# A change to a kernel

A Trainium2 kernel in raw Bass. Each change is traced through the code before it is run; then its result is given, and at the end why.

## The inputs

From the reference program:

~~~python
kernel_name = 'mk_sandwich_d1_jaxref_r8_2a0493'
~~~

The reference program's inputs, by name, type and shape:

~~~text
L0_attn_x: float32 [4, 512, 256]
L0_attn_Wq: float32 [2048, 256]
L0_attn_Wkv: float32 [256, 256]
L0_attn_Wkvh: float32 [32, 256]
L0_attn_Wg: float32 [32, 256]
L0_attn_Wout: float32 [256, 2048]
L0_ffn_router: float32 [256, 8]
L0_ffn_w_up_gate: float32 [8, 256, 352]
L0_ffn_w_down: float32 [8, 176, 256]
L0_ffn_shared_w_up_gate: float32 [256, 1408]
L0_ffn_shared_w_down: float32 [704, 256]
~~~

## The kernel

This version passes the check below. Parts that the changes do not touch are left out, as marked.

~~~python
from contextlib import ExitStack
import numpy as np
import concourse.bass as bass
from concourse import mybir
F32 = mybir.dt.float32
F32R = mybir.dt.float32r
BF16 = mybir.dt.bfloat16
U32 = mybir.dt.uint32
ALU = mybir.AluOpType
ACT = mybir.ActivationFunctionType
AX = mybir.AxisListType
P = 128
EPS = 1e-5
# ... lines 14 to 23 left out
def decoder_layer(nc, x, wq, w0, wout, cos_t, sin_t, ident, causal, before, iota8,
                  router, w_up, w_dn, sw_up, sw_dn, out, dims):
    B, SEQ, H, D, E, NE, NS, CAP, HID, SHID = dims
    T = B * SEQ
    TILES = T // P
    TPB = SEQ // P
    EO = E // P
# ... lines 31 to 33 left out
    SCALE = float(1.0 / np.sqrt(D))
    WCH = 4
# ... lines 36 to 56 left out
    kvh_dram = nc.dram_tensor("kvh_rows", [B * 2 * H, SEQ], F32).ap()
# ... lines 58 to 60 left out
    x_v = x.rearrange("(b t p) e -> b p t e", p=P, t=TPB)
    out_v = out.rearrange("(b t p) e -> b p t e", p=P, t=TPB)
    with ExitStack() as ctx:
        def sem(name):
            return ctx.enter_context(nc.semaphore(name))
        ps = [ctx.enter_context(nc.psum_tensor(f"ps{i}", [P, 512], F32)) for i in range(8)]
# ... lines 67 to 71 left out
        KB = 1024
        SLAB = 207 * KB
        ctx.enter_context(nc.sbuf_tensor("slab", [P, SLAB // 4], F32))
        def place(name, at, shape, dt=F32):
            return nc.alloc_sbuf_tensor_at(name, [P] + list(shape), dt, offset=slab0 + at)
        X_AT, XT_HI, XT_LO, Y_AT = 0, 16 * KB, 32 * KB, 48 * KB
        R1 = 64 * KB
        R2 = R1 + 40 * KB
        PT_AT = R2 + 72 * KB
        ROPE = PT_AT + 10 * KB
        SW0 = ROPE + 4 * KB
        small_at = [SW0 + EO * 2 * PART[0] * 4]
        def small(name, shape, dt=F32):
            size = int(np.prod(shape)) * (2 if dt == BF16 else 4)
            at = small_at[0]
            small_at[0] += -(-size // 32) * 32
            assert small_at[0] <= SLAB
            return place(name, at, shape, dt)
        x_sb = place("x_sb", X_AT, [TILES, E])
        xt_hi = place("xt_hi", XT_HI, [EO, T], F32R)
        xt_lo = place("xt_lo", XT_LO, [EO, T], F32R)
        y_back = place("y_back", XT_HI, [EO, T])
        y_sb = place("y_sb", Y_AT, [TILES, E])
        q_sw = place("q_sw", Y_AT, [SEQ])
        q_cos = place("q_cos", Y_AT + 2 * KB, [SEQ])
# ... lines 97 to 102 stand in the diff
        kt = place("kt", R1 + 32 * KB, [T])
        wo_hi = place("wo_hi", R2, [H, E], F32R)
        wo_lo = place("wo_lo", R2 + 16 * KB, [H, E], F32R)
        wo_raw = place("wo_raw", R2 + 16 * KB, [H, E])
        vp = place("vp", R2 + 32 * KB, [TILES, D])
        q_lo = place("q_lo", R2 + 40 * KB, [2, SEQ], F32R)
        k_lo = place("k_lo", R2 + 44 * KB, [2, SEQ], F32R)
        prob = place("prob", R2 + 48 * KB, [2, PACKED])
        inv_row = place("inv_row", R2 + 58 * KB, [2, SEQ])
        o_t = place("o_t", R2 + 62 * KB, [SEQ])
        o_hi = place("o_hi", R2 + 64 * KB, [2, SEQ], F32R)
        o_lo = place("o_lo", R2 + 68 * KB, [2, SEQ], F32R)
# ... lines 115 to 128 stand in the diff
        after = [R1 + 20 * KB]
# ... lines 130 to 176 left out
        id_f = small("id_f", [P])
        causal_row = small("causal_row", [SEQ])
        zeros = small("zeros", [E])
        vcol = small("vcol", [TPB, B * H])
        stats = small("stats", [TILES, 6])
        mv = small("mv", [TILES, 2])
# ... lines 183 to 188 stand in the diff
        rt_hi, rt_lo = (small(n, [EO, 32], F32R) for n in ("rt_hi", "rt_lo"))
        before_b, ones_b = (small(n, [P], BF16) for n in ("before_b", "ones_b"))
        iota_sb = small("iota_sb", [NE])
# ... lines 192 to 195 left out
        gap, egap, den = (small(n, [TILES]) for n in ("gap", "egap", "den"))
        cw, pos, keep = (small(n, [2, TILES]) for n in ("cw", "pos", "keep"))
        at_in, at_out = (small(n, [2, TILES], U32) for n in ("at_in", "at_out"))
# ... lines 199 to 210 stand in the diff
        gate_psum, gate_copied, v_psum = sem("gate_psum"), sem("gate_copied"), sem("v_psum")
        v_ready = sem("v_ready")
        f_ready, hc_ready, vcol_psum, vcol_ready = sem("f_ready"), sem("hc_ready"), sem("vcol_psum"), sem("vcol_ready")
        wq_hi_ready, wq_ready, wo_hi_ready, wo_ready = (
            sem("wq_hi_ready"), sem("wq_ready"), sem("wo_hi_ready"), sem("wo_ready"))
        q_psum, q_swapped, q_cos_ready, q_sin_ready, q_sum_ready, q_hi_ready, q_ready = (
            sem("q_psum"), sem("q_swapped"), sem("q_cos_ready"), sem("q_sin_ready"), sem("q_sum_ready"),
            sem("q_hi_ready"), sem("q_ready"))
        kh_scaled, kh_hi_ready, kh_ready = sem("kh_scaled"), sem("kh_hi_ready"), sem("kh_ready")
# ... lines 220 to 251 left out
        def tok(b):
            return slice(b * SEQ, (b + 1) * SEQ)
        def head(i):
            return i % H
        def batch(i):
            return i // H
# ... lines 258 to 261 left out
        def wq_part(h):
            return h // WCH if h < WQ_FIRST else h - WQ_FIRST + 2
        def wq_head(i):
            return i + WQ_FIRST if i + WQ_FIRST < H else None
# ... lines 266 to 272 left out
        def xg_src(bank):
            return ps[2][:, 0:EO * P].rearrange("p (o n) -> p o n", o=EO) if bank == 2 else ps[bank][:]
# ... lines 275 to 284 stand in the diff
        LOGIT_BANKS = [(4, 5, 3), (6,)]
# ... lines 286 to 295 left out
        def three_pass(pe, psum, w_hi, w_lo, m_hi, m_lo):
            for o in range(EO):
                for j, (w, m) in enumerate(((w_hi, m_hi), (w_hi, m_lo), (w_lo, m_hi))):
                    last = pe.matmul(psum, w(o), m(o), start=(o == 0 and j == 0),
                                     stop=(o == EO - 1 and j == 2))
            return last
# ... lines 302 to 310 stand in the diff
            sp.dma_start(iota_sb[:], iota8).then_inc(consts_in, 16)
            sp.dma_start(rt_raw[:], router).then_inc(consts_in, 16)
            sp.dma_start(before_f[:], before).then_inc(consts_in, 16)
            for c in range(1, WC):
                sp.dma_start(wq_raw[:, c * WCH:(c + 1) * WCH, :].rearrange("p h (o d) -> p h o d", o=EO),
                             wq[c * WCH:(c + 1) * WCH].rearrange("h p o d -> p h o d")).then_inc(wq_in[c], 16)
                if c == 1:
                    for d in range(WC):
# ... lines 319 to 325 stand in the diff
                    sp.wait_ge(kh_ready, i - 1)
                row = batch(i) * 2 * H + head(i)
                sp.dma_start(kh_row[:, i % 2, :], kvh_dram[row:row + 1, :].to_broadcast([P, SEQ])) \
                    .then_inc(kh_row_in[i % 2], 16)
# ... lines 330 to 340 left out
            def load_shared(part):
                for n, a, at, p_, a2, at2, w in RUNS:
                    if p_ == part:
                        wide, wide2 = min(P, SHID - a * P), SHW[part][a2]
                        src = sw_up[n][:, :, 2 * P * a:2 * P * a + 2 * wide].rearrange("p o (k w) -> p o k w", k=2)
# ... lines 346 to 358 stand in the diff
                    if i == 4:
                        sp.wait_ge(zeros_made, 1)
# ... lines 361 to 401 left out
            for t0, t1 in LAST_LN:
                b = t0 // TPB
                if b < B - 1:
                    sp.wait_ge(out_ready["pool"], t1)
                else:
                    sp.wait_ge(out_ready["dve"], t1 - (B - 1) * TPB)
                sp.dma_start(out_v[b, :, t0 - b * TPB:t1 - b * TPB, :], y_sb[:, t0:t1, :]).then_inc(stored, 16)
# ... lines 409 to 440 stand in the diff
                         wq_raw[:, h0:h1, :].rearrange("p h n -> p (h n)")).then_inc(wq_hi_ready, 1)
# ... lines 442 to 473 stand in the diff
                for k in groups:
                    tiles = S_BANKS[k]
# ... lines 476 to 484 left out
            def first_turned(i):
# ... lines 486 to 488 left out
                col = batch(i) * H + head(i)
# ... lines 490 to 501 stand in the diff
            def head_of_output(i):
# ... lines 503 to 505 left out
                act.copy(o_hi[:, i % 2, :], o_t[:]).then_inc(o_hi_ready, 1)
# ... lines 507 to 522 left out
            def logits_copied(g):
                act.wait_ge(logit_psum, g + 1)
# ... lines 525 to 544 stand in the diff
            for i in range(UNITS):
                if i + 3 < UNITS:
                    swap_q(i + 3)
# ... lines 548 to 553 stand in the diff
                    turned_head(0)
# ... lines 555 to 620 left out
            for n, (t0, t1) in enumerate(LAST_LN):
# ... lines 622 to 626 left out
                for t in range(t0, t1):
                    act.activation(y_sb[:, t, :], y_sb[:, t, :], ACT.Identity, scale=rstd[:, t:t + 1],
                                   bias=out_shift[:, t:t + 1]).then_inc(out_normed, 1)
        @block.tensor
        def _(pe):
# ... lines 632 to 642 stand in the diff
                return three_pass(pe, psum, lambda o: w0_hi[:, o, cols], lambda o: w0_lo[:, o, cols],
                                  lambda o: xt_hi[:, o, tok(b)], lambda o: xt_lo[:, o, tok(b)])
            def gates(b):
# ... lines 646 to 680 stand in the diff
                    pe.wait_ge(q_cos_ready, i)
# ... lines 682 to 688 left out
            def scores(i, groups=range(3)):
# ... lines 690 to 692 left out
                for k in groups:
                    tiles = S_BANKS[k]
                    if i:
                        pe.wait_ge(exp_ready, 3 * (i - 1) + (k + 1))
                    for nt in tiles:
# ... lines 698 to 706 stand in the diff
                for k in groups:
                    if k == 0 and i:
# ... lines 709 to 714 stand in the diff
                        bank, at = pt_slot(mt)
                        for nt in range(mt, NT):
                            src = ROW_AT[nt] + mt * P
# ... lines 718 to 773 left out
            def positions(g):
                pe.wait_ge(chosen_ready, g + 1)
                ts = group_tiles(g)
                dst = ps[TOKEN_BANK[g]][:, POS_AT:POS_AT + (ts.stop - ts.start) * NE]
# ... lines 778 to 797 stand in the diff
                if i + 2 < UNITS:
# ... lines 799 to 801 left out
                    scores(i + 2, [2])
# ... lines 803 to 808 stand in the diff
                    queries(i + 4)
# ... lines 810 to 923 left out
        def _(dve):
            count = [0]
            def done(ins):
                count[0] += 1
                ins.then_inc(dve_c, 1)
                dve.wait_ge(dve_c, count[0])
# ... lines 930 to 933 left out
            for m in (same_expert, same_expert2):
# ... lines 935 to 1003 stand in the diff
            def maxima(i, groups=range(3)):
# ... lines 1005 to 1012 left out
            def rest_turned(i):
# ... lines 1014 to 1016 left out
                for k in (1, 2):
                    dve.wait_ge(pt_psum, 3 * i + (k + 1))
                    for mt in PT_BANKS[k]:
                        bank, at = pt_slot(mt)
                        w = SEQ - mt * P
                        ins = dve.tensor_scalar(pt[:, i % 2, COL_AT[mt]:COL_AT[mt] + w], ps_pt[bank][:, at:at + w],
# ... lines 1023 to 1029 stand in the diff
                dve.wait_ge(o_psum, i + 1)
                dve.wait_ge(inv_row_in[i % 2], 16 * (i // 2 + 1))
# ... lines 1032 to 1034 left out
            def inverses(i):
                dve.wait_ge(exp_ready, 3 * i + 3)
                if i >= 2:
                    dve.wait_ge(inv_stored[i % 2], 16 * (i // 2))
# ... lines 1039 to 1048 stand in the diff
                    .then_inc(wo_ready, 1)
            def take_back(b):
                dve.wait_ge(proj_psum, H * (b + 1))
# ... lines 1052 to 1082 left out
            def rest_of_turned(b):
                for o in range(EO):
                    dve.wait_ge(xt2_hi, b * EO + o + 1)
                    dve.tensor_tensor(xt_lo[:, o, tok(b)], ps[turn_bank(b, o)][:], xt_hi[:, o, tok(b)].bitcast(F32),
                                      ALU.subtract).then_inc(xt2_lo, 1)
            def split_shared(n):
                sw_hi, sw_lo = sw_hl[n]
                dve.wait_ge(sw_in, 16 * EO * RUNS_IN[n])
# ... lines 1091 to 1106 stand in the diff
            for i in range(UNITS):
                if i + 1 < UNITS:
                    inverses(i + 1)
                for b in range(B - 1):
# ... lines 1111 to 1118 left out
                        normalize_y(b, n - 3)
                    if n == 8:
# ... lines 1121 to 1128 stand in the diff
                    cos_q(i + 3)
                rest_turned(i)
# ... lines 1131 to 1141 left out
            def choose(g):
# ... lines 1143 to 1153 left out
                ins = dve.tensor_tensor(gap[:, ts], top[:, ts, 1], top[:, ts, 0], ALU.subtract)
# ... lines 1155 to 1158 left out
                for k in range(2):
                    ins = dve.tensor_tensor(oh[:, k, ts, :], iota_sb[:].unsqueeze(1).to_broadcast([P, nt, NE]),
# ... lines 1161 to 1166 left out
                if g:
                    done(ins)
                    last = group_w[g - 1] - 1
                    ins = dve.tensor_tensor(counts[g][:], counts[g][:],
                                            counts[g - 1][:, :, last:last + 1].to_broadcast([P, NE, nt]), ALU.add)
                ins.then_inc(chosen_ready, 1)
            def find_slots(g):
# ... lines 1174 to 1179 left out
                for k in range(2):
                    ins = dve.tensor_tensor(pos_oh[:, k, ts, :], oh[:, k, ts, :], pos_sb[:, ts, :], ALU.mult)
# ... lines 1182 to 1309 left out
            for t in range((B - 1) * TPB, TILES):
                dve.wait_ge(out_normed, t + 1)
                dve.tensor_tensor(y_sb[:, t, :], x_sb[:, t, :], y_sb[:, t, :], ALU.add).then_inc(out_ready["dve"], 1)
# ... lines 1313 to 1321 stand in the diff
                hs = slice(h0, h1)
                pool.tensor_tensor(wq_lo[:, hs, :, :].rearrange("p h o d -> p (h o d)"),
# ... lines 1324 to 1353 stand in the diff
                pool.wait_ge(kh_row_in[i % 2], 16 * (i // 2 + 1))
                pool.tensor_tensor(kh_row[:, i % 2, :], kt[:, tok(batch(i))], kh_row[:, i % 2, :], ALU.mult) \
                    .then_inc(kh_scaled, 1)
            def rest_of_output(i):
                pool.wait_ge(o_hi_ready, i + 1)
                pool.tensor_tensor(o_lo[:, i % 2, :], o_t[:], o_hi[:, i % 2, :].bitcast(F32), ALU.subtract) \
                    .then_inc(o_lo_ready, 1)
            def add_y(b, half):
                pool.wait_ge(y_n_ready, TPB * b + 2 * half + 2)
                t0 = b * TPB + 2 * half
                xs = x_sb[:, t0:t0 + 2, :].rearrange("p t e -> p (t e)")
                pool.tensor_tensor(xs, xs, y_back[:, half, tok(b)], ALU.add).then_inc(x2_ready, 1)
            def inverse_std2(b, k):
# ... lines 1367 to 1386 stand in the diff
                if i + 3 < UNITS:
                    scale_keys(i + 3)
                    sin_q(i + 3)
                    rotate(i + 3)
                for b in range(B - 1):
# ... lines 1392 to 1394 left out
                    if n == 5 or n == 7:
# ... lines 1396 to 1401 stand in the diff
            pool.wait_ge(slots_cleared, 8 * 16)
# ... lines 1403 to 1444 left out
def kernel(**inputs):
# ... lines 1446 to 1449 left out
    x, wq, wkv, wkvh, wg, wout, router, w_ug, w_dn, sw_ug, sw_dn = (_np.asarray(inputs[n]) for n in (
        "L0_attn_x", "L0_attn_Wq", "L0_attn_Wkv", "L0_attn_Wkvh", "L0_attn_Wg", "L0_attn_Wout", "L0_ffn_router",
        "L0_ffn_w_up_gate", "L0_ffn_w_down", "L0_ffn_shared_w_up_gate", "L0_ffn_shared_w_down"))
    B, SEQ, E = x.shape
    D = wkv.shape[0] // 2
    H = wq.shape[0] // D
    NE, HID = w_dn.shape[:2]
    J = sw_dn.shape[0]
    NS = 2
    EO = E // 128
    CAP = int(_np.ceil(B * SEQ * 2 / NE * 1.25))
# ... lines 1461 to 1469 left out
    tiles = [(i, min(128, SHID - i)) for i in range(0, SHID, 128)]
# ... lines 1471 to 1477 left out
    w0 = _np.concatenate([wkv.T, wkvh.T, wg.T, pad], axis=1)
# ... lines 1479 to 1507 left out
~~~

## The check

Each version is built for the chip and then run in the instruction-level simulator with its race detector on. The run must end, and the outputs must be finite and agree with the reference within bounds. A version can fail by a data race, a semaphore race, a deadlock, NaN or inf, wrong values, a read of memory that it has not written, or a refusal by the build. The simulator fills memory that was never written with NaN and refuses most reads of bytes that still belong to an earlier tile. The race detector takes semaphore waits and drains, with what follows from them, as order. Queue order serves between TensorE's matmuls and transposes, except in the row-tile case below; on another engine it does not order a compute instruction's write after an earlier compute instruction's read, whatever the distance. It also counts as data races, when nothing orders them, two engines on one PSUM bank and 32-partition quadrant, reads included; two matmuls from different row tiles of one tiling mode into one bank and quadrant; and two Pool instructions in which different Q7 cores both read or both write the same 16 partitions, the cores being counted from each operand's start partition. A wait on an engine's compute instruction covers its earlier compute instructions. Most reads of SBUF or PSUM bytes last written under another tensor's name are refused, padding included.

## Change 1, to the kernel above

~~~diff
--- before.py
+++ after.py
@@ -97,6 +97,9 @@
         kh_row = place("kh_row", Y_AT + 4 * KB, [2, SEQ])
         q_hi = place("q_hi", Y_AT + 8 * KB, [2, SEQ], F32R)
         k_hi = place("k_hi", Y_AT + 12 * KB, [2, SEQ], F32R)
+        PLAIN = 2
+        q_rot = place("q_rot", Y_AT + 8 * KB, [PLAIN, SEQ])
+        kh = place("kh", Y_AT + 12 * KB, [PLAIN, SEQ])
         wq_hi = place("wq_hi", R1, [H, EO, D], F32R)
         wq_lo = place("wq_lo", R1 + 16 * KB, [H, EO, D], F32R)
         wq_raw = place("wq_raw", R1 + 16 * KB, [H, EO * D])
@@ -115,14 +118,17 @@
         pt = place("pt", PT_AT, [2, PACKED])
         rope_sb = place("rope_sb", ROPE, [2 * SEQ])
         cos_sb, sin_sb = rope_sb[:, 0:SEQ], rope_sb[:, SEQ:2 * SEQ]
-        xn = place("xn", R2 + 48 * KB, [2, TPB, E])
-        f_t, kvh_t, fcum_t, hc_t, ones_t = (
-            place(n, R2 + 56 * KB + k * 2 * KB, [SEQ])[:, :] for k, n in enumerate(("f_t", "kvh_t", "fcum_t", "hc_t", "ones_t")))
+        xn = place("xn", R1 + 8 * KB, [2, TPB, E])
+        w0_hi = place("w0_hi", R2 + 2 * KB, [EO, 3 * P], F32R)
+        w0_lo = place("w0_lo", R2 + 5 * KB, [EO, 3 * P], F32R)
+        f_t, fcum_t, kvh_t, hc_t = (
+            place(n, R2 + 8 * KB + k * 2 * KB, [SEQ])[:, :] for k, n in enumerate(("f_t", "fcum_t", "kvh_t", "hc_t")))
+        ones_t = place("ones_t", SW0, [SEQ])[:, :]
+        k_sw = place("k_sw", R2 + 42 * KB, [SEQ])
+        k_cos = place("k_cos", R2 + 46 * KB, [SEQ])
         causal_f = place("causal_f", R2 + 66 * KB, [P])
         before_f = place("before_f", R2 + 66 * KB + 512, [P])
         w0_raw = place("w0_raw", R2 + 67 * KB, [EO, 3 * P])
-        w0_hi = place("w0_hi", PT_AT, [EO, 3 * P], F32R)
-        w0_lo = place("w0_lo", PT_AT + 5 * KB, [EO, 3 * P], F32R)
         xn2 = place("xn2", R1, [TILES, E])
         GR = 20
         got = place("got", R1, [GR, E])
@@ -183,6 +189,7 @@
         eps_sb = small("eps_sb", [1])
         std, rstd, shift, var_eps = (small(n, [TILES]) for n in ("std", "rstd", "shift", "var_eps"))
         neg_half = small("neg_half", [TPB])
+        neg_mean = small("neg_mean", [TILES])
         neg_max, row_sum = (small(n, [2, NT]) for n in ("neg_max", "row_sum"))
         row_inv, inv_t = (small(n, [2, NT, SQ]) for n in ("row_inv", "inv_t"))
         rt_raw = small("rt_raw", [EO, 32])
@@ -199,12 +206,14 @@
         id_in, rope_in, consts_in, w0_in = sem("id_in"), sem("rope_in"), sem("consts_in"), sem("w0_in")
         wq_in, wo_in = ([sem(f"{n}{c}") for c in range(WC)] for n in ("wq_in", "wo_in"))
         x_in = [sem(f"x_in{b}") for b in range(B)]
+        x_in_rest = sem("x_in_rest")
         kh_row_in = [sem(f"kh_row_in{r}") for r in range(2)]
         kvh_stored = sem("kvh_stored")
         dve_c = sem("dve_c")
         w0_hi_ready, w0_split, rt_hi_ready, consts_made = (
             sem("w0_hi_ready"), sem("w0_split"), sem("rt_hi_ready"), sem("consts_made"))
         var_ready, std_ready, xn_ready = sem("var_ready"), sem("std_ready"), sem("xn_ready")
+        rstd_ready, xshift_ready = sem("rstd_ready"), sem("xshift_ready")
         xt_psum, xt_hi_ready, xt_lo_ready = sem("xt_psum"), sem("xt_hi_ready"), sem("xt_lo_ready")
         k_psum, k_swapped, k_cos_ready, k_sin_ready, kt_ready = (
             sem("k_psum"), sem("k_swapped"), sem("k_cos_ready"), sem("k_sin_ready"), sem("kt_ready"))
@@ -275,10 +284,9 @@
         def xg_dst(buf, o):
             return buf[:, :, XG_W:CAP] if o is None else buf[:, o, 0:XG_W]
         YO_BANKS = [(0, 2), (2, 2), (4, 1)]
-        def first_turn_bank(b, o):
-            return ((4, 5), (6, 1))[b % 2][o]
-        def gate_bank(b):
-            return 2 + b % 2
+        TURN_BANKS = [(4, 5), (6, 3), (7, 4), (4, 5)]
+        GATE_BANK, KEY_BANK, VALUE_BANK = [2, 4, 5, 6], [1, 5, 6, 7], [7, 6, 7, 4]
+        FACTOR_STEP = 5
         def turn_bank(b, o):
             return (1 if b < B - 1 else 0) + o
         GROUPS = [tuple(range(B - 1)), (B - 1,)]
@@ -302,9 +310,9 @@
         block = ctx.enter_context(nc.Block())
         @block.sync
         def _(sp):
-            sp.dma_start(x_sb[:, 0:TPB, :], x_v[0]).then_inc(x_in[0], 16)
+            sp.dma_start(x_sb[:, 0:2, :], x_v[0, :, 0:2, :]).then_inc(x_in[0], 16)
+            sp.dma_start(w0_raw[:], w0).then_inc(w0_in, 16)
             sp.dma_start(id_f[:], ident).then_inc(id_in, 16)
-            sp.dma_start(w0_raw[:], w0).then_inc(w0_in, 16)
             for b in range(1, B):
                 sp.dma_start(x_sb[:, b * TPB:(b + 1) * TPB, :], x_v[b]).then_inc(x_in[b], 16)
             sp.dma_start(causal_f[:], causal).then_inc(consts_in, 16)
@@ -319,7 +327,7 @@
                         sp.dma_start(wo_raw[:, d * WCH:(d + 1) * WCH, :],
                                      wout[d * WCH:(d + 1) * WCH].rearrange("h d e -> d h e")).then_inc(wo_in[d], 16)
             sp.wait_ge(hc_ready, 1)
-            sp.dma_start(kvh_dram, hc_t).then_inc(kvh_stored, 16)
+            sp.dma_start(kvh_dram[0:2 * H, :], hc_t[0:2 * H, :]).then_inc(kvh_stored, 16)
             sp.wait_ge(kvh_stored, 16)
             def load_kh_row(i):
                 if i >= 2:
@@ -346,13 +354,18 @@
                         dst = sw_raw[part][:, :, 2 * P * a2:2 * P * a2 + 2 * wide2].rearrange("p o (k w) -> p o k w", k=2)
                         for o in range(EO):
                             sp.dma_start(dst[:, o, :, at2:at2 + w], src[:, o, :, at:at + w]).then_inc(sw_in, 16)
-            load_shared(0)
             for i in range(2, 5):
                 load_kh_row(i)
                 if i == 3:
                     spread_inverse(0)
             spread_inverse(1)
             for i in range(UNITS):
+                if i == FACTOR_STEP - 1:
+                    sp.wait_ge(hc_ready, 2)
+                    sp.dma_start(kvh_dram[2 * H:, :], hc_t[2 * H:, :]).then_inc(kvh_stored, 16)
+                if i == FACTOR_STEP:
+                    sp.wait_ge(kvh_stored, 32)
+                    load_shared(0)
                 if i + 5 < UNITS:
                     load_kh_row(i + 5)
                 if 4 <= i < 12:
@@ -409,32 +422,41 @@
             sp.wait_ge(stored, 16 * len(LAST_LN))
         @block.scalar
         def _(act):
+            act.dma_start(x_sb[:, 2:TPB, :], x_v[0, :, 2:TPB, :]).then_inc(x_in_rest, 16)
+            act.dma_start(wq_raw[:, 0:WCH, :].rearrange("p h (o d) -> p h o d", o=EO),
+                          wq[0:WCH].rearrange("h p o d -> p h o d")).then_inc(wq_in[0], 16)
             act.dma_start(cos_sb, cos_t).then_inc(rope_in, 16)
             act.dma_start(sin_sb, sin_t).then_inc(rope_in, 16)
-            act.dma_start(wq_raw[:, 0:WCH, :].rearrange("p h (o d) -> p h o d", o=EO),
-                          wq[0:WCH].rearrange("h p o d -> p h o d")).then_inc(wq_in[0], 16)
-            def std_of(b):
-                act.wait_ge(var_ready, (b + 1) * TPB)
-                act.activation(std[:, b * TPB:(b + 1) * TPB], mv[:, b * TPB:(b + 1) * TPB, 1], ACT.Sqrt,
-                               bias=eps_sb[:, 0:1]).then_inc(std_ready, 1)
+            def std_of_first():
+                act.wait_ge(var_ready, 1)
+                act.activation(std[:, 0:TPB], mv[:, 0:TPB, 1], ACT.Sqrt, bias=eps_sb[:, 0:1]).then_inc(std_ready, 1)
+            def normalize_x(b):
+                act.wait_ge(xshift_ready, b)
+                if b >= 2:
+                    act.wait_ge(xt_psum, (b - 1) * EO)
+                for t in range(TPB):
+                    g = b * TPB + t
+                    act.activation(xn[:, b % 2, t, :], x_sb[:, g, :], ACT.Identity, scale=rstd[:, g:g + 1],
+                                   bias=shift[:, g:g + 1]).then_inc(xn_ready, 1)
             def head_of(b):
                 for o in range(EO):
                     act.wait_ge(xt_psum, b * EO + o + 1)
-                    act.copy(xt_hi[:, o, tok(b)], ps[first_turn_bank(b, o)][:]).then_inc(xt_hi_ready, 1)
+                    act.copy(xt_hi[:, o, tok(b)], ps[TURN_BANKS[b][o]][:]).then_inc(xt_hi_ready, 1)
             def gates_of(b):
                 act.wait_ge(gate_psum, b + 1)
-                rows, src = slice(2 * H * b, 2 * H * (b + 1)), ps[gate_bank(b)]
-                act.copy(kvh_t[rows, :], src[0:2 * H, :])
-                act.copy(f_t[rows, :], src[2 * H:4 * H, :]).then_inc(gate_copied, 1)
+                rows, src = slice(2 * H * b, 2 * H * (b + 1)), ps[GATE_BANK[b]]
+                if b:
+                    act.copy(kvh_t[rows, :], src[0:2 * H, :])
+                act.activation(f_t[rows, :], src[2 * H:4 * H, :], ACT.Exp, scale=-1.0).then_inc(gate_copied, 1)
             def swapped_keys(b):
                 act.wait_ge(k_psum, b + 1)
                 if b:
                     act.wait_ge(kt_ready, b)
-                act.mul(q_sw[0:64, :], ps[0][64:128, :], -SCALE)
-                act.mul(q_sw[64:128, :], ps[0][0:64, :], -SCALE).then_inc(k_swapped, 1)
+                act.mul(k_sw[0:64, :], ps[KEY_BANK[b]][64:128, :], -SCALE)
+                act.mul(k_sw[64:128, :], ps[KEY_BANK[b]][0:64, :], -SCALE).then_inc(k_swapped, 1)
             def values_of(b):
                 act.wait_ge(v_psum, b + 1)
-                act.copy(vp[:, b * TPB:(b + 1) * TPB, :], ps[7][:]).then_inc(v_ready, 1)
+                act.copy(vp[:, b * TPB:(b + 1) * TPB, :], ps[VALUE_BANK[b]][:]).then_inc(v_ready, 1)
             def head_of_wq(h0, h1):
                 act.wait_ge(wq_in[h0 // WCH], 16)
                 act.copy(wq_hi[:, h0:h1, :, :].rearrange("p h o d -> p (h o d)"),
@@ -442,32 +464,10 @@
             def head_of_wo(h):
                 act.wait_ge(wo_in[h // WCH], 16)
                 act.copy(wo_hi[:, h, :], wo_raw[:, h, :]).then_inc(wo_hi_ready, 1)
-            std_of(0)
-            head_of(0)
-            std_of(1)
-            gates_of(0)
-            head_of(1)
-            std_of(2)
-            swapped_keys(0)
-            head_of(2)
-            values_of(0)
-            std_of(3)
-            gates_of(1)
-            swapped_keys(1)
-            head_of(3)
-            gates_of(2)
-            values_of(1)
-            head_of_wq(0, WCH)
-            gates_of(3)
-            swapped_keys(2)
-            act.wait_ge(gate_copied, B)
-            act.activation(f_t, f_t, ACT.Sigmoid).then_inc(f_ready, 1)
-            values_of(2)
-            swapped_keys(3)
-            head_of_wq(WCH, 2 * WCH)
             def swap_q(i):
                 act.wait_ge(q_psum, i + 1)
-                act.wait_ge(q_ready, i) if i else act.wait_ge(kt_ready, B)
+                if i:
+                    act.wait_ge(q_ready, i)
                 act.copy(q_sw[0:64, :], ps_qo[64:128, :])
                 act.copy(q_sw[64:128, :], ps_qo[0:64, :]).then_inc(q_swapped, 1)
             def exps(i, groups=range(3)):
@@ -490,12 +490,12 @@
                 act.activation(pt[:, i % 2, COL_AT[0]:COL_AT[0] + SEQ], ps_pt[0][:], ACT.Copy,
                                scale=vcol[:, 0, col:col + 1]).then_inc(pt_first_ready, 1)
             def head_of_keys(i):
-                act.wait_ge(kh_scaled, i + 1)
+                act.wait_ge(kh_scaled, i + 1 - PLAIN)
                 if i >= 2:
                     act.wait_ge(s_psum, 3 * (i - 1))
                 act.copy(k_hi[:, i % 2, :], kh_row[:, i % 2, :]).then_inc(kh_hi_ready, 1)
             def head_of_queries(i):
-                act.wait_ge(q_sum_ready, i + 1)
+                act.wait_ge(q_sum_ready, i + 1 - PLAIN)
                 if i >= 2:
                     act.wait_ge(s_psum, 3 * (i - 1))
                 act.copy(q_hi[:, i % 2, :], q_sw[:]).then_inc(q_hi_ready, 1)
@@ -525,20 +525,45 @@
                 for n, bank in enumerate(LOGIT_BANKS[g]):
                     ins = act.copy(logit_rows[32 * n:32 * (n + 1), :], ps[bank][0:32, :])
                 ins.then_inc(logit_copied, 1)
+            def factors_as_columns(k):
+                act.wait_ge(vcol_psum, k + 1)
+                if k:
+                    src = ps[5][:].rearrange("p (m b c) -> p m b c", m=TPB, b=B)[:, :, 1:, H:]
+                    act.copy(vcol[:, :, H:].rearrange("p m (b h) -> p m b h", b=B - 1), src).then_inc(vcol_ready, 1)
+                else:
+                    src = ps[3][:, 0:TPB * 2 * H].rearrange("p (m c) -> p m c", m=TPB)[:, :, H:]
+                    act.copy(vcol[:, :, 0:H], src).then_inc(vcol_ready, 1)
+            std_of_first()
+            act.wait_ge(w0_in, 16)
+            act.copy(w0_hi[:], w0_raw[:]).then_inc(w0_hi_ready, 1)
+            head_of_wq(0, WCH)
+            head_of(0)
+            normalize_x(1)
+            gates_of(0)
+            swapped_keys(0)
+            head_of(1)
+            values_of(0)
+            normalize_x(2)
             swap_q(0)
-            act.wait_ge(vcol_psum, 1)
-            act.copy(vcol[:].rearrange("p m (b h) -> p m b h", b=B),
-                     ps[3][:].rearrange("p (m b c) -> p m b c", m=TPB, b=B)[:, :, :, H:]).then_inc(vcol_ready, 1)
-            head_of_keys(0)
-            values_of(3)
-            head_of_queries(0)
+            gates_of(1)
+            swapped_keys(1)
+            values_of(1)
+            head_of(2)
             swap_q(1)
-            head_of_keys(1)
-            head_of_queries(1)
+            factors_as_columns(0)
+            normalize_x(3)
+            head_of_wq(WCH, 2 * WCH)
+            swap_q(2)
+            gates_of(2)
             exps(0)
-            swap_q(2)
+            swapped_keys(2)
+            head_of(3)
+            values_of(2)
             head_of_keys(2)
             head_of_queries(2)
+            gates_of(3)
+            swapped_keys(3)
+            values_of(3)
             exps(1)
             for h in range(WO_FIRST):
                 head_of_wo(h)
@@ -548,6 +573,8 @@
                 first_turned(i)
                 if i + 3 < UNITS:
                     head_of_keys(i + 3)
+                if i == FACTOR_STEP:
+                    factors_as_columns(1)
                 if wq_head(i) is not None:
                     head_of_wq(wq_head(i), wq_head(i) + 1)
                 if i == UNITS - 1:
@@ -632,11 +659,15 @@
             pe.wait_ge(id_in, 16)
             def turn_x(b):
                 pe.wait_ge(xn_ready, (b + 1) * TPB)
-                if b >= 2:
-                    pe.wait_ge(xt_lo_ready, (b - 1) * EO)
+                if b == 2:
+                    pe.wait_ge(v_ready, 1)
+                    pe.wait_ge(gate_copied, 2)
+                if b == 3:
+                    pe.wait_ge(xt_lo_ready, 3 * EO)
+                    pe.wait_ge(gate_copied, 3)
                 for o in range(EO):
                     for t in range(TPB):
-                        ins = pe.transpose(ps[first_turn_bank(b, o)][:, t * P:(t + 1) * P],
+                        ins = pe.transpose(ps[TURN_BANKS[b][o]][:, t * P:(t + 1) * P],
                                            xn[:, b % 2, t, o * P:(o + 1) * P], id_f[:])
                     ins.then_inc(xt_psum, 1)
             def project_rows(psum, cols, b):
@@ -646,35 +677,24 @@
                 pe.wait_ge(w0_split, 1)
                 pe.wait_ge(xt_lo_ready, (b + 1) * EO)
                 if b >= 2:
-                    pe.wait_ge(gate_copied, b - 1)
-                project_rows(ps[gate_bank(b)][:], slice(2 * P, 3 * P), b).then_inc(gate_psum, 1)
+                    pe.wait_ge(k_cos_ready, b)
+                project_rows(ps[GATE_BANK[b]][:], slice(2 * P, 3 * P), b).then_inc(gate_psum, 1)
             def keys(b):
-                if b:
-                    pe.wait_ge(k_cos_ready, b)
-                project_rows(ps[0][:], slice(0, P), b).then_inc(k_psum, 1)
+                if b >= 2:
+                    pe.wait_ge(v_ready, b)
+                project_rows(ps[KEY_BANK[b]][:], slice(0, P), b).then_inc(k_psum, 1)
             def values(b):
-                if b:
-                    pe.wait_ge(v_ready, b)
                 for t in range(TPB):
                     ts = slice(b * SEQ + t * P, b * SEQ + (t + 1) * P)
-                    ins = three_pass(pe, ps[7][:, t * P:(t + 1) * P], lambda o: xt_hi[:, o, ts], lambda o: xt_lo[:, o, ts],
-                                     lambda o: w0_hi[:, o, P:2 * P], lambda o: w0_lo[:, o, P:2 * P])
+                    ins = three_pass(pe, ps[VALUE_BANK[b]][:, t * P:(t + 1) * P], lambda o: xt_hi[:, o, ts],
+                                     lambda o: xt_lo[:, o, ts], lambda o: w0_hi[:, o, P:2 * P], lambda o: w0_lo[:, o, P:2 * P])
                 ins.then_inc(v_psum, 1)
-            turn_x(0)
-            gates(0)
-            turn_x(1)
-            keys(0)
-            values(0)
-            turn_x(2)
-            gates(1)
-            keys(1)
-            turn_x(3)
-            gates(2)
-            values(1)
-            gates(3)
-            keys(2)
-            values(2)
-            keys(3)
+            def turn_factors(k):
+                pe.wait_ge(hc_ready, k + 1)
+                bank, n = (5, 2 * H * B) if k else (3, 2 * H)
+                for mt in range(TPB):
+                    ins = pe.transpose(ps[bank][:, mt * n:(mt + 1) * n], hc_t[0:n, mt * P:(mt + 1) * P], id_f[0:n, 0:n])
+                ins.then_inc(vcol_psum, 1)
             def queries(i):
                 if i:
                     pe.wait_ge(q_swapped, i)
@@ -698,9 +718,11 @@
                         bank, at = s_slot(nt)
                         w = P * (nt + 1)
                         qs = slice(nt * P, (nt + 1) * P)
-                        for j, (q_, k_) in enumerate(((q_hi, k_hi), (q_hi, k_lo), (q_lo, k_hi))):
+                        passes = ((q_rot, kh),) if i < PLAIN else ((q_hi, k_hi), (q_hi, k_lo), (q_lo, k_hi))
+                        for j, (q_, k_) in enumerate(passes):
                             ins = pe.matmul(ps_s[bank][:, at:at + w], q_[:, r, qs], k_[:, r, 0:w],
-                                            start=(nt == tiles[0] and j == 0), stop=(nt == tiles[-1] and j == 2))
+                                            start=(nt == tiles[0] and j == 0),
+                                            stop=(nt == tiles[-1] and j == len(passes) - 1))
                     ins.then_inc(s_psum, 1)
             def turn_probs(i, groups):
                 pe.wait_ge(exp_ready, 3 * i + 3)
@@ -709,6 +731,8 @@
                         pe.wait_ge(pt_rest_ready, 2 * i)
                     if k == 1 and i:
                         pe.wait_ge(pt_rest_ready, 2 * i - 1)
+                    if k == 1 and i == FACTOR_STEP + 1:
+                        pe.wait_ge(vcol_ready, 2)
                     if k == 2:
                         pe.wait_ge(pt_first_ready, i + 1)
                     for mt in PT_BANKS[k]:
@@ -778,20 +802,31 @@
                 pe.matmul(dst, before_b[:], chosen[g][:].rearrange("p e t -> p (e t)"), start=True, stop=False)
                 pe.matmul(dst, ones_b[:], counts[g][:].rearrange("p e t -> p (e t)"), start=False, stop=True) \
                     .then_inc(pos_psum, 1)
-            pe.wait_ge(consts_made, 1)
-            pe.wait_ge(k_cos_ready, B)
+            turn_x(0)
+            gates(0)
+            keys(0)
+            values(0)
+            turn_x(1)
             queries(0)
-            pe.wait_ge(hc_ready, 1)
-            for mt in range(TPB):
-                ins = pe.transpose(ps[3][:, mt * P:(mt + 1) * P], hc_t[:, mt * P:(mt + 1) * P], id_f[:])
-            ins.then_inc(vcol_psum, 1)
-            values(3)
+            gates(1)
+            keys(1)
+            values(1)
             queries(1)
+            turn_x(2)
+            turn_factors(0)
+            pe.wait_ge(k_cos_ready, 1)
             pe.wait_ge(vcol_ready, 1)
             scores(0)
             queries(2)
+            gates(2)
+            keys(2)
+            values(2)
+            turn_x(3)
             scores(1)
+            gates(3)
+            keys(3)
             queries(3)
+            values(3)
             pe.wait_ge(v_ready, B)
             for i in range(UNITS):
                 turn_probs(i, [0, 1])
@@ -803,6 +838,11 @@
                 if i == UNITS - 1:
                     turn(0)
                 weigh_values(i)
+                if i == FACTOR_STEP:
+                    turn_factors(1)
+                if i == 1:
+                    pe.wait_ge(gate_copied, B)
+                    pe.wait_ge(k_cos_ready, B)
                 if i:
                     gather_output(i - 1)
                 if i + 4 < UNITS:
@@ -935,69 +975,58 @@
                 done(dve.memset(m[:], 1.0))
                 dve.memset(m[:, :, 0:1], 0.0)
             done(dve.memset(ones_t, 1.0))
-            def mean_var(b, src, ready):
+            def stats_of_x(b):
+                ts = slice(b * TPB, (b + 1) * TPB)
+                dve.wait_ge(x_in[b], 16)
                 for t in range(b * TPB, (b + 1) * TPB):
-                    ins = dve.bn_stats(stats[:, t, :], src[:, t, :])
+                    if t == 2:
+                        dve.wait_ge(x_in_rest, 16)
+                    ins = dve.bn_stats(stats[:, t, :], x_sb[:, t, :])
                 done(ins)
                 for t in range(b * TPB, (b + 1) * TPB):
-                    dve.bn_aggr(mv[:, t, :], stats[:, t, :]).then_inc(ready, 1)
-            def inverse_std(b, ready, n):
-                dve.wait_ge(ready, n)
-                done(dve.reciprocal(rstd[:, b * TPB:(b + 1) * TPB], std[:, b * TPB:(b + 1) * TPB]))
-            def normalize_x(b):
-                inverse_std(b, std_ready, b + 1)
-                dve.wait_ge(var_ready, (b + 1) * TPB)
+                    ins = dve.bn_aggr(mv[:, t, :], stats[:, t, :])
+                if b:
+                    done(ins)
+                    dve.tensor_scalar(neg_mean[:, ts], mv[:, ts, 0], -1.0, None, ALU.mult)
+                    dve.tensor_scalar(var_eps[:, ts], mv[:, ts, 1], EPS, None, ALU.add).then_inc(var_ready, 1)
+                else:
+                    ins.then_inc(var_ready, 1)
+            def normalize_first():
+                dve.wait_ge(std_ready, 1)
+                done(dve.reciprocal(rstd[:, 0:TPB], std[:, 0:TPB]))
                 for t in range(TPB):
-                    g = b * TPB + t
-                    dve.tensor_scalar(xn[:, b % 2, t, :], x_sb[:, g, :], mv[:, g, 0:1], rstd[:, g:g + 1],
+                    dve.tensor_scalar(xn[:, 0, t, :], x_sb[:, t, :], mv[:, t, 0:1], rstd[:, t:t + 1],
                                       ALU.subtract, ALU.mult).then_inc(xn_ready, 1)
             def rest_of(b):
                 for o in range(EO):
                     dve.wait_ge(xt_hi_ready, b * EO + o + 1)
-                    dve.tensor_tensor(xt_lo[:, o, tok(b)], ps[first_turn_bank(b, o)][:],
+                    dve.tensor_tensor(xt_lo[:, o, tok(b)], ps[TURN_BANKS[b][o]][:],
                                       xt_hi[:, o, tok(b)].bitcast(F32), ALU.subtract).then_inc(xt_lo_ready, 1)
             def cos_of_keys(b):
                 if b:
                     dve.wait_ge(kt_ready, b)
                 dve.wait_ge(k_swapped, b + 1)
-                dve.scalar_tensor_tensor(q_cos[:], ps[0][:], -SCALE, cos_sb, ALU.mult, ALU.mult) \
+                dve.scalar_tensor_tensor(k_cos[:], ps[KEY_BANK[b]][:], -SCALE, cos_sb, ALU.mult, ALU.mult) \
                     .then_inc(k_cos_ready, 1)
-            def roped_keys(b):
-                dve.wait_ge(k_cos_ready, b + 1)
-                dve.wait_ge(k_sin_ready, b + 1)
-                dve.tensor_tensor(kt[:, tok(b)], q_cos[:], q_sw[:], ALU.add).then_inc(kt_ready, 1)
-            def stats_of_x(b):
-                dve.wait_ge(x_in[b], 16)
-                mean_var(b, x_sb, var_ready)
-            def factors():
-                dve.memset(fcum_t[:, 0:1], 1.0)
-                dve.wait_ge(f_ready, 1)
-                done(dve.tensor_tensor_scan(fcum_t[:, 1:SEQ], f_t[:, 0:SEQ - 1], ones_t[:, 0:SEQ - 1], 1.0,
+            def sigmoids(k):
+                n = 2 * H * B if k else 2 * H
+                dve.wait_ge(gate_copied, B if k else 1)
+                done(dve.tensor_scalar(f_t[0:n, :], f_t[0:n, :], 1.0, None, ALU.add))
+                done(dve.reciprocal(f_t[0:n, :], f_t[0:n, :]))
+            def products_of_gates(k):
+                n = 2 * H * B if k else 2 * H
+                dve.memset(fcum_t[0:n, 0:1], 1.0)
+                done(dve.tensor_tensor_scan(fcum_t[0:n, 1:SEQ], f_t[0:n, 0:SEQ - 1], ones_t[0:n, 0:SEQ - 1], 1.0,
                                             ALU.mult, ALU.mult))
-                done(dve.tensor_tensor(kvh_t, kvh_t, fcum_t, ALU.mult))
-                dve.tensor_tensor_scan(hc_t, ones_t, kvh_t, 0.0, ALU.mult, ALU.add).then_inc(hc_ready, 1)
-            stats_of_x(0)
-            normalize_x(0)
-            stats_of_x(1)
-            rest_of(0)
-            normalize_x(1)
-            stats_of_x(2)
-            rest_of(1)
-            normalize_x(2)
-            stats_of_x(3)
-            dve.wait_ge(rope_in, 32)
-            cos_of_keys(0)
-            rest_of(2)
-            roped_keys(0)
-            normalize_x(3)
-            cos_of_keys(1)
-            rest_of(3)
-            roped_keys(1)
-            cos_of_keys(2)
-            roped_keys(2)
-            factors()
-            cos_of_keys(3)
-            roped_keys(3)
+            def scaled_gates(k):
+                n = 2 * H * B if k else 2 * H
+                done(dve.tensor_tensor(kvh_t[0:n, :], kvh_t[0:n, :] if k else ps[GATE_BANK[0]][0:n, :], fcum_t[0:n, :], ALU.mult))
+            def sums_of_gates(k):
+                n = 2 * H * B if k else 2 * H
+                if k:
+                    dve.wait_ge(vcol_ready, 1)
+                    dve.wait_ge(kvh_stored, 16)
+                dve.tensor_tensor_scan(hc_t[0:n, :], ones_t[0:n, :], kvh_t[0:n, :], 0.0, ALU.mult, ALU.add).then_inc(hc_ready, 1)
             def cos_q(i):
                 dve.wait_ge(q_swapped, i + 1)
                 dve.tensor_tensor(q_cos[:], ps_qo[:], cos_sb, ALU.mult).then_inc(q_cos_ready, 1)
@@ -1023,7 +1052,7 @@
                                                 vcol[:, mt, col:col + 1], None, ALU.mult)
                     ins.then_inc(pt_rest_ready, 1)
             def rest_of_keys(i):
-                dve.wait_ge(kh_hi_ready, i + 1)
+                dve.wait_ge(kh_hi_ready, i + 1 - PLAIN)
                 dve.tensor_tensor(k_lo[:, i % 2, :], kh_row[:, i % 2, :], k_hi[:, i % 2, :].bitcast(F32), ALU.subtract) \
                     .then_inc(kh_ready, 1)
             def divide_output(i):
@@ -1039,10 +1068,6 @@
                 done(dve.reciprocal(row_inv[:, i % 2, :, 0], row_sum[:, i % 2, :]))
                 dve.transpose(inv_t[:, i % 2, :, :].rearrange("p t c -> p (t c)"),
                               row_inv[:, i % 2, :, :].rearrange("p t c -> p (t c)")).then_inc(inv_ready, 1)
-            def rest_of_wq(h):
-                dve.wait_ge(wq_hi_ready, wq_part(h) + 1)
-                dve.tensor_tensor(wq_lo[:, h, :, :].rearrange("p o d -> p (o d)"), wq_raw[:, h, :],
-                                  wq_hi[:, h, :, :].bitcast(F32).rearrange("p o d -> p (o d)"), ALU.subtract).then_inc(wq_ready, 1)
             def rest_of_wo(h):
                 dve.wait_ge(wo_hi_ready, h + 1)
                 dve.tensor_tensor(wo_lo[:, h, :], wo_raw[:, h, :], wo_hi[:, h, :].bitcast(F32), ALU.subtract) \
@@ -1091,16 +1116,38 @@
                 dve.tensor_copy(sw_hi, sw_raw[n]).then_inc(sw_split_hi, 1)
                 dve.wait_ge(sw_split_hi, n + 1)
                 dve.tensor_tensor(sw_lo, sw_raw[n], sw_hi.bitcast(F32), ALU.subtract).then_inc(sw_split, 1)
+            def first_scaled_keys(i):
+                dve.wait_ge(kh_row_in[i], 16)
+                dve.wait_ge(kt_ready, 1)
+                dve.tensor_tensor(kh[:, i, :], kt[:, tok(0)], kh_row[:, i, :], ALU.mult).then_inc(kh_ready, 1)
+            stats_of_x(0)
+            normalize_first()
+            stats_of_x(1)
+            rest_of(0)
+            stats_of_x(2)
+            sigmoids(0)
+            products_of_gates(0)
+            dve.wait_ge(rope_in, 32)
+            cos_of_keys(0)
+            scaled_gates(0)
+            sums_of_gates(0)
+            rest_of(1)
+            cos_q(0)
+            stats_of_x(3)
+            cos_of_keys(1)
+            first_scaled_keys(0)
+            cos_q(1)
+            first_scaled_keys(1)
+            rest_of(2)
             dve.wait_ge(consts_made, 1)
-            cos_q(0)
-            rest_of_keys(0)
-            cos_q(1)
-            rest_of_keys(1)
             maxima(0)
             cos_q(2)
+            cos_of_keys(2)
+            rest_of(3)
+            inverses(0)
             rest_of_keys(2)
-            inverses(0)
             maxima(1)
+            cos_of_keys(3)
             dve.wait_ge(vcol_ready, 1)
             for h in range(WO_FIRST):
                 rest_of_wo(h)
@@ -1121,8 +1168,14 @@
                         stats_of_x2(b)
                     if n == 11:
                         scale_x2(b)
-                if i and wq_head(i - 1) is not None:
-                    rest_of_wq(wq_head(i - 1))
+                if i == 0:
+                    sigmoids(1)
+                if i == 1:
+                    products_of_gates(1)
+                if i == 2:
+                    scaled_gates(1)
+                if i == 3:
+                    sums_of_gates(1)
                 if i and wo_head(i - 1) is not None:
                     rest_of_wo(wo_head(i - 1))
                 if i + 3 < UNITS:
@@ -1313,9 +1366,8 @@
         @block.gpsimd
         def _(pool):
             pool.memset(zeros[:], 0.0).then_inc(zeros_made, 1)
-            pool.wait_ge(w0_in, 16)
-            pool.tensor_copy(w0_hi[:], w0_raw[:]).then_inc(w0_hi_ready, 1)
             pool.wait_ge(w0_hi_ready, 1)
+            pool.wait_ge(xn_ready, TPB)
             pool.tensor_tensor(w0_lo[:], w0_raw[:], w0_hi[:].bitcast(F32), ALU.subtract).then_inc(w0_split, 1)
             def rest_of_wq(h0, h1):
                 pool.wait_ge(wq_hi_ready, wq_part(h0) + 1)
@@ -1324,30 +1376,38 @@
                                    wq_raw[:, hs, :].rearrange("p h n -> p (h n)"),
                                    wq_hi[:, hs, :, :].bitcast(F32).rearrange("p h o d -> p (h o d)"),
                                    ALU.subtract).then_inc(wq_ready, 1)
-            pool.wait_ge(rope_in, 32)
-            for b in range(B):
+            def inverse_std(b):
+                ts = slice(b * TPB, (b + 1) * TPB)
+                pool.wait_ge(var_ready, b + 1)
+                pool.tensor_tensor(rstd[:, ts], var_eps[:, ts], neg_half[:], ALU.pow).then_inc(rstd_ready, 1)
+                pool.wait_ge(rstd_ready, b)
+                pool.tensor_tensor(shift[:, ts], neg_mean[:, ts], rstd[:, ts], ALU.mult).then_inc(xshift_ready, 1)
+            def constants():
+                pool.wait_ge(consts_in, 4 * 16)
+                pool.tensor_scalar(before_b[:], before_f[:], -1.0, None, ALU.add)
+                pool.tensor_copy(rt_hi[:], rt_raw[:]).then_inc(rt_hi_ready, 1)
+                pool.wait_ge(rt_hi_ready, 1)
+                pool.tensor_tensor(rt_lo[:], rt_raw[:], rt_hi[:].bitcast(F32), ALU.subtract)
+                pool.memset(causal_row[:, 0:SEQ - P], 0.0)
+                pool.tensor_scalar(causal_row[:, SEQ - P:], causal_f[:], -1.0, None, ALU.mult).then_inc(consts_made, 1)
+            def roped_keys(b):
                 pool.wait_ge(k_swapped, b + 1)
-                pool.tensor_tensor(q_sw[:], q_sw[:], sin_sb, ALU.mult).then_inc(k_sin_ready, 1)
-                if b == 0:
-                    pool.wait_ge(consts_in, 4 * 16)
-                    pool.wait_ge(id_in, 16)
-                    pool.tensor_scalar(before_b[:], before_f[:], -1.0, None, ALU.add)
-                    pool.tensor_copy(rt_hi[:], rt_raw[:]).then_inc(rt_hi_ready, 1)
-                    pool.wait_ge(rt_hi_ready, 1)
-                    pool.tensor_tensor(rt_lo[:], rt_raw[:], rt_hi[:].bitcast(F32), ALU.subtract)
-                    pool.memset(causal_row[:, 0:SEQ - P], 0.0)
-                    pool.tensor_scalar(causal_row[:, SEQ - P:], causal_f[:], -1.0, None, ALU.mult).then_inc(consts_made, 1)
-                if b == 2:
-                    rest_of_wq(0, WCH)
+                pool.tensor_tensor(k_sw[:], k_sw[:], sin_sb, ALU.mult).then_inc(k_sin_ready, 1)
+                pool.wait_ge(k_sin_ready, b + 1)
+                pool.wait_ge(k_cos_ready, b + 1)
+                pool.tensor_tensor(kt[:, tok(b)], k_cos[:], k_sw[:], ALU.add).then_inc(kt_ready, 1)
             def sin_q(i):
                 pool.wait_ge(q_swapped, i + 1)
                 pool.tensor_tensor(q_sw[:], q_sw[:], sin_sb, ALU.mult).then_inc(q_sin_ready, 1)
             def rotate(i):
                 pool.wait_ge(q_cos_ready, i + 1)
                 pool.wait_ge(q_sin_ready, i + 1)
-                pool.tensor_tensor(q_sw[:], q_cos[:], q_sw[:], ALU.add).then_inc(q_sum_ready, 1)
+                if i < PLAIN:
+                    pool.tensor_tensor(q_rot[:, i, :], q_cos[:], q_sw[:], ALU.add).then_inc(q_ready, 1)
+                else:
+                    pool.tensor_tensor(q_sw[:], q_cos[:], q_sw[:], ALU.add).then_inc(q_sum_ready, 1)
             def rest_of_queries(i):
-                pool.wait_ge(q_hi_ready, i + 1)
+                pool.wait_ge(q_hi_ready, i + 1 - PLAIN)
                 pool.tensor_tensor(q_lo[:, i % 2, :], q_sw[:], q_hi[:, i % 2, :].bitcast(F32), ALU.subtract) \
                     .then_inc(q_ready, 1)
             def scale_keys(i):
@@ -1367,20 +1427,25 @@
                 pool.wait_ge(var2_ready, 2 * b + k + 1)
                 ts = slice(b * TPB, (b + 1) * TPB)
                 pool.tensor_tensor(rstd[:, ts], var_eps[:, ts], neg_half[:], ALU.pow).then_inc(rstd2_ready, 1)
-            pool.wait_ge(kt_ready, B)
+            inverse_std(1)
+            rest_of_wq(0, WCH)
+            inverse_std(2)
+            pool.wait_ge(rope_in, 32)
+            roped_keys(0)
             sin_q(0)
             rotate(0)
-            scale_keys(0)
-            rest_of_queries(0)
+            inverse_std(3)
+            constants()
+            roped_keys(1)
             sin_q(1)
             rotate(1)
-            scale_keys(1)
-            rest_of_queries(1)
-            rest_of_wq(WCH, 2 * WCH)
             scale_keys(2)
             sin_q(2)
             rotate(2)
+            rest_of_wq(WCH, 2 * WCH)
+            roped_keys(2)
             rest_of_queries(2)
+            roped_keys(3)
             for i in range(UNITS):
                 if i:
                     rest_of_output(i - 1)
@@ -1396,6 +1461,8 @@
                         add_y(b, n // 7)
                 if i + 3 < UNITS:
                     rest_of_queries(i + 3)
+                if i and wq_head(i - 1) is not None:
+                    rest_of_wq(wq_head(i - 1), wq_head(i - 1) + 1)
             rest_of_output(UNITS - 1)
             inverse_std2(B - 1, 0)
             inverse_std2(B - 1, 1)
~~~

### Trace

1. Hunks in order.
- New names `q_rot`/`kh` lie over `q_hi`/`k_hi`; `xn` moves to R1+8K; `w0_hi`/`w0_lo` to R2+2K/5K.
- `f_t`, `fcum_t`, `kvh_t`, `hc_t` move to R2+8..16K, `ones_t` to SW0; `k_sw` R2+42K and `k_cos` R2+46K are new.
- `neg_mean`, `x_in_rest`, `rstd_ready`, `xshift_ready` are added, with new bank tables.
- SP: x split, two stores of `hc_t`, a later `load_shared(0)`.
- ACT: `normalize_x`, Exp gates, new order.
- PE: new waits and order, plain scores for units 0 and 1, `turn_factors`.
- DVE: factors in two rounds, `first_scaled_keys`.
- Pool: `inverse_std`, `roped_keys`, all of `rest_of_wq`.

2. Sizes. The 512-column rearrangement gives 2·H·B = 128, so B=4, H=16, SEQ=512, TPB=4, EO=2. `w0_hi` is 2·384·4 = 3 KiB, R2+2..5K; `w0_lo` 5..8K; the four gate tensors fill 8..16K without overlap. `neg_mean` adds 64 bytes.

3. Does `xn` (R1+8..16K) meet `wq_hi`? Heads are 1 KiB each. Heads 0..7 end at 8K. Head 8 is written at ACT step 0, after `values_of(3)` waited `v_psum` 4, which follows `turn_x(3)` on PE. Closed.

4. Do `k_sw` and `k_cos` meet `q_lo` and `k_lo`? They occupy slot 1 of each. Unit 3 is the first to write slot 1. Pool's `rest_of_queries(3)` waits `q_hi_ready` 2, from ACT after `q_sum_ready` 2, from `rotate(3)`, which follows `roped_keys(3)`. DVE's `rest_of_keys(3)` waits `kh_hi_ready` 2, which rests on `kh_scaled` 2, also after `roped_keys(3)`. Both are ordered.

5. Normalization. `xn_ready` gets 4 from DVE. ACT's first increment follows `xt_psum` 2, which needs those 4, so no mixed wait arises. `var_ready` grows one per batch; Pool waits b+1, then `rstd_ready` b. The arithmetic is x·rstd + (−mean·rstd), the same value. Slot 0 at b=2 waits `xt_psum` 2; slot 1 at b=3 waits 4. Tiles 2 and 3 of x wait `x_in_rest`.

6. PSUM walk in PE order.
- turn0 4,5; gates0 2; keys0 1; values0 7; turn1 6,3.
- gates1 in 4 and keys1 in 5 follow `xt_lo_ready` 4; values1 in 6 likewise.
- turn2 in 7,4 waits `v_ready` 1 and `gate_copied` 2. Factors in 3 follow turn1's readers.
- scores(0) waits `k_cos_ready` 1 and `vcol_ready` 1. DVE's read of bank 2 in `scaled_gates(0)` precedes `hc_ready` 1, already waited.
- gates2 in 5 waits `k_cos_ready` 2; keys2 in 6 waits `v_ready` 2; values2 in 7 follows `xt_lo_ready` 6.
- turn3 in 4,5 waits `xt_lo_ready` 6 and `gate_copied` 3; gates3 in 6 waits `k_cos_ready` 3; keys3 in 7 waits `v_ready` 3; values3 in 4 follows `xt_lo_ready` 8.
- Loop entry waits `v_ready` 4. Bank 6 is released through `pt_first_ready`, issued by ACT after `gates_of(3)`. At i=1 the PE waits `gate_copied` 4 and `k_cos_ready` 4 before gathering.
The Trainium skill's PSUM page makes bank and quadrant the unit to guard; each handoff visible here is guarded so.

7. Could the prologue hang? ACT `normalize_x(1)` needs DVE stats(1) and Pool, neither needing later ACT work. `swap_q(0)` needs `wq_ready` 1, issued by Pool between std 1 and 2. `swapped_keys(1)` needs `kt_ready` 1, from Pool's `roped_keys(0)`, after `cos_of_keys(0)`. DVE `cos_q(0)` needs `swap_q(0)`; PE `queries(1)` needs that cosine. `swap_q(2)` needs `queries(2)`, placed after scores(0), and `q_ready` 2. `exps(0)` needs `maxima(0)`, after `rest_of(2)`. scores(1) needs `exps(0)`, and `gates_of(3)` follows in ACT. `values_of(3)` needs `queries(3)`, which needs `cos_q(2)`, issued before. No cycle.

8. Key rows. SP stores rows 0..31 after `hc_ready` 1; units 0 and 1 load them. `load_kh_row(2)` needs `kh_ready` 1, `load_kh_row(4)` needs 3, given by `rest_of_keys(2)`. The counts shifted by PLAIN agree: unit 2 waits 1 for `kh_scaled` and `q_sum_ready`.

9. Are plain buffers read under the right name? `q_rot`/`kh` slots 0,1 are written by Pool and DVE and read by scores(0),(1). ACT's `q_hi`/`k_hi` for unit 2 waits `s_psum` 3, for unit 3 `s_psum` 6. With one pass, `stop` falls at j=0. Closed.

10. Does the second factor round spoil the first? `sigmoids(1)` transforms rows 0..31 twice, leaving a finite wrong value there. Only rows 32 on are stored, and `factors_as_columns(1)` takes b from 1. Overwriting `hc_t` waits `vcol_ready` 1 and `kvh_stored` 16. Rows 32..127 of `f_t` and `kvh_t` are ready by `gate_copied` 4. Round one's reads are fenced by later `done` waits on DVE. Exp(−g), plus 1, reciprocal is the sigmoid.

11. Step 5. SP at i=4 waits `hc_ready` 2, from DVE step 3, whose inverse rows appear to have been spread earlier. `turn_factors(1)` writes bank 5 after `weigh_values(5)`; PE waits `vcol_ready` 2 before the next group 1. The inner waits of `weigh_values` are left out. Unit 16 is the first to need rows 32+, well later. `load_shared(0)` follows `kvh_stored` 32, so `ones_t` at SW0 is finished; PART[0] must be at least 128, not shown.

12. `wo_hi` heads 2..7 cover w0; they are written after `values_of(3)`, hence after its last read. Heads 8..15 cover the gate tensors. WO_FIRST is left out; with a modest value head 8 comes after DVE step 1 and head 14 after step 5. This stays unproved.

13. Pool's `rest_of_wq` for head 8 is at step 1; `queries(8)` is at PE step 4. `wq_ready` now has one incrementer. The removed PE wait on `consts_made` is held by DVE before `maxima(0)`.

14. No certain fault appears. The riskiest accesses are the gate tensors under `wo_hi` and bank 5 at step 5; the next overwrite of the latter is closed by `pe.wait_ge(vcol_ready, 2)`. The likely forecast is a pass, with remaining doubt in unseen constants.

Verdict before the run: it passes the check (chance of passing: 77 in 100).

### Result

The version passed the check. It also gave the right result on a Trainium2 chip.

## Why change 1 passed

A near version failed with a semaphore race:

~~~text
SemaphoreRace: Pool (I-10911) increments semaphore 159:kh_ready from 1 to 2 and is not ordered after SP (I-191)'s wait for it >= 1, which can be met by DVE (I-8396) (incremented it to 1) and also by this update: on hardware the wait may pass after either.
~~~

From that version to this one:

~~~diff
--- before.py
+++ after.py
@@ -1117,8 +1117,8 @@
                 dve.wait_ge(sw_split_hi, n + 1)
                 dve.tensor_tensor(sw_lo, sw_raw[n], sw_hi.bitcast(F32), ALU.subtract).then_inc(sw_split, 1)
-            def first_scaled_keys():
-                dve.wait_ge(kh_row_in[0], 16)
+            def first_scaled_keys(i):
+                dve.wait_ge(kh_row_in[i], 16)
                 dve.wait_ge(kt_ready, 1)
-                dve.tensor_tensor(kh[:, 0, :], kt[:, tok(0)], kh_row[:, 0, :], ALU.mult).then_inc(kh_ready, 1)
+                dve.tensor_tensor(kh[:, i, :], kt[:, tok(0)], kh_row[:, i, :], ALU.mult).then_inc(kh_ready, 1)
             stats_of_x(0)
             normalize_first()
@@ -1136,6 +1136,7 @@
             stats_of_x(3)
             cos_of_keys(1)
-            first_scaled_keys()
+            first_scaled_keys(0)
             cos_q(1)
+            first_scaled_keys(1)
             rest_of(2)
             dve.wait_ge(consts_made, 1)
@@ -1412,9 +1413,6 @@
             def scale_keys(i):
                 pool.wait_ge(kh_row_in[i % 2], 16 * (i // 2 + 1))
-                if i < PLAIN:
-                    pool.tensor_tensor(kh[:, i, :], kt[:, tok(0)], kh_row[:, i, :], ALU.mult).then_inc(kh_ready, 1)
-                else:
-                    pool.tensor_tensor(kh_row[:, i % 2, :], kt[:, tok(batch(i))], kh_row[:, i % 2, :], ALU.mult) \
-                        .then_inc(kh_scaled, 1)
+                pool.tensor_tensor(kh_row[:, i % 2, :], kt[:, tok(batch(i))], kh_row[:, i % 2, :], ALU.mult) \
+                    .then_inc(kh_scaled, 1)
             def rest_of_output(i):
                 pool.wait_ge(o_hi_ready, i + 1)
@@ -1440,5 +1438,4 @@
             constants()
             roped_keys(1)
-            scale_keys(1)
             sin_q(1)
             rotate(1)
~~~

The easiest place to break was `kh_ready`. SP's `load_kh_row(2)` waits `sp.wait_ge(kh_ready, i - 1)`, that is 1, and then overwrites `kh_row` slot 0. That 1 must mean that unit 0's key product has finished reading the slot.

In the near version DVE made unit 0's product and Pool's `scale_keys(1)` made unit 1's, and both incremented `kh_ready`. Pool's queue placed `scale_keys(1)` after `roped_keys(1)`. This needs `k_cos_ready` 2 from `cos_of_keys(1)`, but nothing from the following `first_scaled_keys()`. Pool's increment could therefore land first, and SP could reload slot 0 while DVE still read it. The message names this pair: DVE's increment to 1, Pool's from 1 to 2, and SP's wait for 1. The rule behind the message is that an increment by another engine that can also meet a wait must be ordered after that wait or after the increments that the wait counts.

Here `first_scaled_keys(0)` and `first_scaled_keys(1)` both run on DVE, and `rest_of_keys` supplies every later increment from DVE too. Counts 1, 2, 3 thus mean units 0, 1, 2 in order. `scale_keys` now increments only `kh_scaled`.

`xn_ready` does change hands, from DVE to ACT. ACT's first increment follows `xt_psum` 2, after PE's wait, and `xshift_ready` 1, after Pool's wait for `TPB`.

The trace in hindsight. The forecast was right. Steps 8 and 9 came nearest: they checked the `kh_ready` counts and said DVE writes `kh`, but never asked whether one engine makes every increment. Step 13 asked that only of `wq_ready`. Step 5 closed the mixed `xn_ready` for PE and omitted Pool's `pool.wait_ge(xn_ready, TPB)`; the chain through `xshift_ready` closes it. Steps 6, 7 and 10 did most of the work for the pass: bank handoffs, prologue order and the second factor round. Steps 6, 11 and 12 rested partly on left-out bank groups, `PART[0]` and `WO_FIRST`. The pass settles for the checker that `ones_t`, bank 5 and the gate tensors under `wo_hi` are safe; the chip run shows only a right result.

To carry over. When a change moves some producers of a counted semaphore to another engine, list every incrementer and every waiter, and check that each increment by a second engine is ordered after the earlier waits it could meet, or after the increments that those waits count.
